# Graph network: two attention layers and a tensor product over edges

A Trainium2 kernel in Tile, and a series of changes to it. Each change is traced through the code, then its result is given.

`gnn_kernel` loads the edge lists into SBUF, builds per-group tables such as `FG`, `LG` and `SEL`, scales the weights into `wm`, and reduces eight columns of tests in `bad` to one `flag`. `sorted_path` takes edges in groups of `U` = 4 tiles of 128: GpSimd gathers node rows by indirect DMA, VectorE builds one-hot tiles, and TensorE uses them to sum messages by node in PSUM. A partial sum that runs over into the next group is carried by a matmul with a column of `SEL`. `sums` does the tensor product on four planes of `M` and stores rows in `out_d`, and `nodes_out` adds those rows to the node rows `xt`. Pools with a fixed number of slots per tag hold the tiles, and the framework derives the waits from each tile's reads and writes.

## The inputs

The reference program's inputs, by name, type and shape:

~~~text
x: float32 [12500, 128]
src: int32 [200000]
dst: int32 [200000]
edge_attr_9: float32 [200000, 9]
edge_weight: float32 [200000]
L0_gnn_Wq1: float32 [128, 128]
L0_gnn_bq1: float32 [128]
L0_gnn_Wk1: float32 [128, 128]
L0_gnn_bk1: float32 [128]
L0_gnn_Wv1: float32 [128, 128]
L0_gnn_bv1: float32 [128]
L0_gnn_We1: float32 [1, 128]
L0_gnn_Ws1: float32 [128, 128]
L0_gnn_bs1: float32 [128]
L0_gnn_Wq2: float32 [128, 128]
L0_gnn_bq2: float32 [128]
L0_gnn_Wk2: float32 [128, 128]
L0_gnn_bk2: float32 [128]
L0_gnn_Wv2: float32 [128, 128]
L0_gnn_bv2: float32 [128]
L0_gnn_We2: float32 [1, 128]
L0_gnn_Ws2: float32 [128, 128]
L0_gnn_bs2: float32 [128]
L1_gnn_w0: float32 [32, 1, 32]
L1_gnn_w1: float32 [32, 1, 32]
L1_gnn_w2: float32 [32, 1, 32]
L1_gnn_w3: float32 [32, 1, 32]
L1_gnn_w4: float32 [32, 1, 32]
~~~

## The kernel

This version passes the check below. Parts that the changes do not touch are left out, as marked.

~~~python
import math
from contextlib import ExitStack
import concourse.bass as bass
import concourse.tile as tile
from concourse import mybir
from concourse.bass import ds
from concourse.masks import make_identity
from concourse._compat import with_exitstack
F32 = mybir.dt.float32
BF16 = mybir.dt.bfloat16
I32 = mybir.dt.int32
AF = mybir.ActivationFunctionType
OP = mybir.AluOpType
AX = mybir.AxisListType
P = 128
U = 4
UNROLL = 2
BIG = 1.0e30
BG = 8
FAR = 1.0e6
EPS = 1e-05
def general_path(ctx: ExitStack, tc: tile.TileContext, x, src, dst, edge_attr, edge_weight, conv1, conv2, tpw, out,
                 srcI, dstF, ewF):
    nc = tc.nc
    N, D = x.shape
    E = src.shape[0]
    H, C = 4, D // 4
    NW = -(-N // P)
    NT = -(-E // P)
    NG = -(-NT // P)
    TP = NG * P
    assert D == P and NT + U <= TP
    LASTN = N - (NW - 1) * P
    FULLT = E // P
    TAIL = E - FULLT * P
    CW = C + 2
    QD = D + H
    cpool = ctx.enter_context(tc.tile_pool(name="consts", bufs=1))
    dram = ctx.enter_context(tc.tile_pool(name="dram", bufs=1, space=bass.MemoryType.DRAM))
    psum = ctx.enter_context(tc.tile_pool(name="psum", bufs=1, space=bass.MemoryType.PSUM))
    kv1_d = dram.tile([NW * P, 2 * D], F32, name="kv1_d")
    kv2_d = dram.tile([NW * P, 2 * D], F32, name="kv2_d")
    h_d = dram.tile([NW * P, D], F32, name="h_d")
    ident = cpool.tile([P, P], F32, name="ident")
    make_identity(nc, ident)
    identb = cpool.tile([P, P], BF16, name="identb")
    nc.vector.tensor_copy(identb, ident)
    iota = cpool.tile([P, P], F32, name="iota")
    nc.gpsimd.iota(iota, pattern=[[1, P]], base=0, channel_multiplier=0, allow_small_or_imprecise_dtypes=True)
    negbig = cpool.tile([P, 1], F32, name="negbig")
    nc.vector.memset(negbig, -BIG)
    eps = cpool.tile([P, 1], F32, name="eps")
    nc.vector.memset(eps, EPS)
    xst = ExitStack()
    X = xst.enter_context(tc.tile_pool(name="xs", bufs=1)).tile([P, NW, D], F32, name="X")
    x_d = dram.tile([NW * P, D], F32, name="x_d")
# ... lines 57 to 61 left out
    tab = cpool.tile([1, 2, P], I32, name="tab")
    def load_rows(t, dram_ap, g):
        a, b = g * P, min((g + 1) * P, FULLT)
        nc.sync.dma_start(t[0:b - a, :], dram_ap[a * P:b * P].rearrange("(t e) -> t e", e=P))
        if b < (g + 1) * P and TAIL:
            nc.sync.dma_start(t[b - a:b - a + 1, 0:TAIL], dram_ap[b * P:E].rearrange("(o e) -> o e", o=1))
    with tc.tile_pool(name="eprep", bufs=2) as ep:
        mn = ep.tile([P, NG], F32, name="mn", bufs=1)
        mx = ep.tile([P, NG], F32, name="mx", bufs=1)
        for g in range(NG):
            last = g == NG - 1
            di = ep.tile([P, P], I32, name="di")
            df = ep.tile([P, P], F32, name="df")
# ... lines 75 to 79 left out
            if last:
                lt = ep.tile([P, P], F32, name="lt")
# ... lines 82 to 84 left out
        mnT = ep.tile([P, TP], F32, name="mnT", bufs=1)
        mxT = ep.tile([P, TP], F32, name="mxT", bufs=1)
        for g in range(NG):
            for t, m in ((mnT, mn), (mxT, mx)):
                pt = psum.tile([P, P], F32, name="ot")
                nc.tensor.transpose(pt, m[:, g:g + 1].to_broadcast([P, P]), ident)
                nc.scalar.copy(t[:, g * P:(g + 1) * P], pt)
        w0 = ep.tile([P, 2], F32, name="w0", bufs=1)
        nc.gpsimd.iota(w0, pattern=[[P - 1, 2]], base=0, channel_multiplier=P, allow_small_or_imprecise_dtypes=True)
        tt = ep.tile([P, TP], F32, name="tt", bufs=1)
# ... lines 95 to 98 left out
        rng = ep.tile([P, 4], F32, name="rng", bufs=1)
# ... lines 100 to 109 left out
        for j, c in ((0, 0), (1, 2)):
            pt = psum.tile([1, P], F32, name="ot")
# ... lines 112 to 116 left out
    for li, (Wq, bq, Wk, bk, Wv, bv, We, Ws, bs) in enumerate((conv1, conv2)):
        wt = cpool.tile([P, 4, D], F32, name=f"W{li}")
        bt = cpool.tile([P, 4, D], F32, name=f"B{li}")
# ... lines 120 to 122 left out
        wet = cpool.tile([P, D], F32, name=f"We{li}")
# ... lines 124 to 129 left out
    def layernorm_pass(rs, write):
        with tc.tile_pool(name="ln", bufs=3) as lp:
            st = lp.tile([P, NW, 6], F32, name="st", bufs=1)
            mv = lp.tile([P, NW, 2], F32, name="mv", bufs=1)
# ... lines 134 to 142 left out
    with tc.tile_pool(name="big", bufs=1) as bp:
        Q = bp.tile([P, NW, QD], F32, name="Q")
        nrm = bp.tile([P, NW, 2], F32, name="nrm")
        def times(pool, h, w_, n):
            pt = psum.tile([P, P], F32, name="ot")
            nc.tensor.transpose(pt, h, ident)
            hT = pool.tile([P, P], F32, name="hT")
            nc.scalar.copy(hT, pt)
            pp = psum.tile([P, n, D], F32, name="qd", bufs=2)
            nc.tensor.matmul(pp.rearrange("p a b -> p (a b)"), hT, w_, start=True, stop=True)
            return pp
        def project(pool, li, h, wi, kv_rows):
            n = 3 + li
            pp = times(pool, h, W[li][:, 0:n, :].rearrange("p a b -> p (a b)"), n)
            kv = pool.tile([P, 2, D], F32, name="kvw")
            nc.vector.tensor_add(kv, pp[:, 1:3, :], Bi[li][:, 1:3, :])
            nc.sync.dma_start(kv_rows, kv.rearrange("p a b -> p (a b)"))
            q = pool.tile([P, QD], F32, name="qn")
            nc.vector.tensor_add(q[:, 0:D], pp[:, 0, :], Bi[li][:, 0, :])
            qe = pool.tile([P, D], F32, name="qe")
# ... lines 163 to 165 left out
            if li == 1:
                s = pool.tile([P, D], F32, name="sn")
                nc.vector.tensor_add(s, pp[:, 3, :], Bi[li][:, 3, :])
                nc.vector.tensor_add(wi(X), s, wi(X))
        def first(lp, w, r, b):
            h = lp.tile([P, D], F32, name="h")
            nc.scalar.activation(h, X[:, w, :], AF.Relu, bias=b, scale=r)
            project(lp, 0, h, lambda t: t[:, w, :], kv1_d[w * P:(w + 1) * P, :])
        layernorm_pass(nrm, first)
        def conv(li, kv_d, finish):
            with ExitStack() as st:
                wp = st.enter_context(tc.tile_pool(name=f"conv{li}", bufs=1))
                qw = wp.tile([P, QD], F32, name="qw")
                iw = wp.tile([P, P], F32, name="iw")
                m = wp.tile([P, H], F32, name="m")
                acc = wp.tile([P, H, CW], F32, name="acc")
                base = wp.tile([P, 1], F32, name="base")
                sp = st.enter_context(tc.tile_pool(name=f"stages{li}", bufs=1))
                nc.vector.memset(base, 0.0)
                with tc.For_i(0, NW, 1) as w:
                    nc.scalar.copy(qw, Q[:, ds(w, 1), :].rearrange("p a b -> p (a b)"))
                    nc.vector.tensor_scalar(iw, iota, base, None, op0=OP.add)
                    nc.vector.tensor_scalar(base, base, float(P), None, op0=OP.add)
                    nc.vector.memset(m, -BIG)
                    nc.vector.memset(acc, 0.0)
                    t0 = nc.values_load(tab[0:1, 0, ds(w, 1)], min_val=0, max_val=NT - 1)
                    ns = nc.values_load(tab[0:1, 1, ds(w, 1)], min_val=0, max_val=-(-NT // U))
                    stages = conv_stages(wp, lambda i: nc.snap(t0 + i * U, min_val=0, max_val=NT - 1), kv_d, qw, iw, m, acc)
                    tc.For_i_pipelined(stages, 0, ns, 1, pool=sp, unroll=UNROLL)
                    finish(wp, w, m, acc)
        def conv_stages(wp, tile_of, kv_d, qw, iw, m, acc):
            def load(pipe, i):
# ... lines 198 to 209 left out
                O = pipe.intermediate_tile([P, U, P], F32, name="O")
                for u in range(U):
                    nc.vector.tensor_scalar(O[:, u, :], iw, dd[:, u:u + 1], None, op0=OP.is_equal)
                po = psum.tile([P, U, P], F32, name="ot")
                for u in range(U):
                    nc.tensor.transpose(po[:, u, :], O[:, u, :], ident)
                OT = pipe.intermediate_tile([P, U, P], F32, name="OT")
# ... lines 217 to 220 left out
            def add_up(pipe, i, prev):
                kv, ew, O, OT, neg = prev
                prod = wp.tile([P, U, D], F32, name="prod", bufs=2)
                al = wp.tile([P, U, H], F32, name="al", bufs=2)
                ae = wp.tile([P, U, H], F32, name="ae", bufs=2)
                for g in range(0, U, 2):
                    pq = psum.tile([P, 2, 256], F32, name="qd", bufs=2)
# ... lines 228 to 235 left out
                mt = wp.tile([P, U // 2, H], F32, name="mt", bufs=2)
                for g in range(0, U, 2):
                    pb = psum.tile([P, 2, H, P], F32, name="bb", bufs=2)
# ... lines 239 to 246 left out
                mo = wp.tile([P, H], F32, name="mo", bufs=2)
# ... lines 248 to 250 left out
                corr = wp.tile([P, H], F32, name="corr", bufs=2)
                nc.vector.tensor_sub(corr, mo, m)
                nc.scalar.activation(corr, corr, AF.Exp)
                pm = psum.tile([P, U, H], F32, name="sm")
# ... lines 255 to 257 left out
                msg = wp.tile([P, U, H, CW], F32, name="msg", bufs=2)
# ... lines 259 to 263 left out
                pa = psum.tile([P, H, CW], F32, name="sm")
# ... lines 265 to 270 left out
        def conv_out(wp, li, acc):
            r = wp.tile([P, H, 1], F32, name="r")
            nc.vector.tensor_scalar(r, acc[:, :, C:C + 1], 1e-30, None, op0=OP.max)
            nc.vector.reciprocal(r, r)
            o = wp.tile([P, H, C + 2], F32, name="o")
            nc.vector.tensor_mul(o, acc, r.to_broadcast([P, H, CW]))
            y = wp.tile([P, H, C], F32, name="y")
# ... lines 278 to 280 left out
        def finish1(wp, w, m, acc):
            y = conv_out(wp, 0, acc)
            wi = lambda t: t[:, ds(w, 1), :].rearrange("p a b -> p (a b)")
            nw_ = wp.tile([P, 2], F32, name="nw")
            nc.vector.tensor_copy(nw_, wi(nrm))
            h0 = wp.tile([P, D], F32, name="h0")
            nc.scalar.activation(h0, wi(X), AF.Relu, bias=nw_[:, 1:2], scale=nw_[:, 0:1])
            ps = times(wp, h0, W[0][:, 3, :], 1)
            h1 = wp.tile([P, D], F32, name="h1")
            nc.vector.tensor_add(h1, y, Bi[0][:, 3, :])
            nc.vector.tensor_add(h1, h1, ps[:, 0, :])
            project(wp, 1, h1, wi, kv2_d[ds(w * P, P), :])
        def finish2(wp, w, m, acc):
            y = conv_out(wp, 1, acc)
            wi = lambda t: t[:, ds(w, 1), :].rearrange("p a b -> p (a b)")
            nc.vector.tensor_add(wi(X), y, wi(X))
        conv(0, kv1_d, finish1)
        conv(1, kv2_d, finish2)
    def second(lp, w, r, b):
        h = lp.tile([P, D], F32, name="h")
        nc.scalar.activation(h[:, 0:32], X[:, w, 0:32], AF.Relu, bias=b, scale=r)
        nc.scalar.activation(h[:, 32:128].rearrange("p (i c) -> p i c", i=3),
                             X[:, w, 32:128].rearrange("p (c i) -> p i c", i=3), AF.Relu, bias=b, scale=r)
        nc.sync.dma_start(h_d[w * P:(w + 1) * P, :], h)
    with tc.tile_pool(name="nrm2", bufs=1) as np_:
        layernorm_pass(np_.tile([P, NW, 2], F32, name="nrm2"), second)
    nc.sync.dma_start(x_d[:, :].rearrange("(w p) d -> p w d", p=P), X)
    xst.close()
    NB = 13
    NC = -(-NB // 4)
    RB = (NB - 4 * (NC - 1)) * 32
# ... lines 312 to 316 left out
    with ExitStack() as st:
        NS = 13
        eap = st.enter_context(tc.tile_pool(name="ea", bufs=1))
        ea = eap.tile([P, NS, TP], F32, name="ea")
        tmap = {4: (2, 6), 5: (1, 3), 7: (5, 7)}
        with tc.tile_pool(name="aprep", bufs=2) as ap_:
            for g in range(NG):
                rows = ap_.tile([P, P, 9], F32, name="rows")
# ... lines 325 to 333 left out
                for j0 in range(0, 9, 4):
                    n = min(4, 9 - j0)
                    pt = psum.tile([P, 4, P], F32, name="qd", bufs=2)
# ... lines 337 to 351 left out
        wp = st.enter_context(tc.tile_pool(name="tp", bufs=1))
        wl = wp.tile([P, NC, mul], F32, name="wl")
        WB = wp.tile([P, NC, D], F32, name="WB")
# ... lines 355 to 360 left out
        iw = wp.tile([P, P], F32, name="iw3")
        acc = wp.tile([P, NC, P], F32, name="acc3")
        base = wp.tile([P, 1], F32, name="base3")
        nc.vector.memset(base, 0.0)
        sp = st.enter_context(tc.tile_pool(name="stages", bufs=1))
        def tp_stages(tile_of):
            def load(pipe, i):
# ... lines 368 to 379 left out
                O = pipe.intermediate_tile([P, U, P], F32, name="O")
# ... lines 381 to 383 left out
            def add_up(pipe, i, prev):
                hg, sh, O = prev
                M = wp.tile([P, U, NB * 32], F32, name="M", bufs=2)
# ... lines 387 to 393 left out
                tm = wp.tile([P, 2, U, 3, mul], F32, name="tm", bufs=1)
# ... lines 395 to 400 left out
                pg = psum.tile([P, NC, P], F32, name="qd", bufs=2)
# ... lines 402 to 409 left out
        with tc.For_i(0, NW, 1) as w:
# ... lines 411 to 417 left out
            py = psum.tile([P, D], F32, name="sm")
# ... lines 419 to 421 left out
            xw = wp.tile([P, D], F32, name="xw")
# ... lines 423 to 426 left out
AHEAD = 4
CHAIN = 4
SLACK = 3
KW = 7
MIX = 352
def batch_sizes(ngr):
    return [min(BG, ngr - g) for g in range(0, ngr, BG)]
def window_steps(nw, ngr):
    return [min(math.ceil(ngr * math.sqrt((w + 1) / nw)) + SLACK, ngr) for w in range(nw)]
def query_steps(nw, ngr):
    sizes, out, e = batch_sizes(ngr), [], -1
    for n in sizes:
        e += n
        out += [e + 6, e + 8]
    return {KW + k: s for k, s in enumerate(out[:nw - KW])}
class Shared:
    pass
def sorted_path(ctx: ExitStack, tc: tile.TileContext, sh_: Shared, x, edge_attr, out):
    nc = tc.nc
    N, D = x.shape
    E = edge_attr.shape[0]
    H, C = 4, D // 4
    NW = -(-N // P)
    NT = -(-E // P)
    NGR = -(-NT // U)
    LASTN = N - (NW - 1) * P
    FULLT, TAIL = E // P, E % P
    CW = C + 2
    SW = H * CW
    QD = D + H
    AW = QD + 2 * D
    GE = U * P
    LF = sh_.seg_d.shape[1]
    SQ = 2 * BG + 1
    r3 = math.sqrt(1.0 / 3.0)
    LAG = BG + CHAIN
    sizes = batch_sizes(NGR)
    NB = len(sizes)
# ... lines 465 to 473 left out
    dram = ctx.enter_context(tc.tile_pool(name="fdram", bufs=1, space=bass.MemoryType.DRAM))
    xs_d = dram.tile([NW * P, D], F32, name="fxs")
    x2_d = dram.tile([NW * P, D], F32, name="fx2")
    hm_d = dram.tile([NW * P, MIX], F32, name="fhm")
    sum_d = [dram.tile([NW * P + P, SW], F32, name=f"fsum{i}") for i in range(2)]
    out_d = dram.tile([NW * P + P, D], F32, name="fout")
    SPE = mybir.EngineType.SP
    window = lambda t, w: t[w * P:(w + 1) * P, :]
    npsum = ctx.enter_context(tc.tile_pool(name="fpsum", bufs=1, space=bass.MemoryType.PSUM))
    iob = npsum.tile([P, P], F32, name="iob")
# ... lines 484 to 486 left out
    def bases(*where):
        _, v = nc.values_load_multi_w_load_instructions(
            sh_.bases[0:1, where[0]:where[-1] + 1], engines=[SPE], min_val=0, max_val=N - 1,
            skip_runtime_bounds_check_because="the list is in order here, its first node is 0 and its last below N")
        return v
    def one_hot(pool, g, hot_bufs=LAG + 2):
        O = pool.tile([P, U, P], F32, name="O", bufs=hot_bufs)
        nc.vector.tensor_tensor(O, iob[:, None, :].to_broadcast([P, U, P]),
                                REL[:, g * U:(g + 1) * U, None].to_broadcast([P, U, P]), op=OP.is_equal)
        return O
    def gather(t, rows, g):
        for u in range(U):
            nc.gpsimd.indirect_dma_start(
                out=t[:, u, :], out_offset=None, in_=rows[:, :],
                in_offset=bass.IndirectOffsetOnAxis(ap=srcI[:, g * U + u:g * U + u + 1], axis=0))
    def node_mean(pool, li, A):
        A4 = A.rearrange("p (h c) -> p h c", c=CW)
        r = pool.tile([P, H, 1], F32, name="r", bufs=2)
# ... lines 505 to 507 left out
        y = pool.tile([P, D], F32, name="y", bufs=3)
# ... lines 509 to 512 left out
    def node_transposed(pool, nd, h):
        nc.tensor.transpose(nd[:, 0:P], h, ident)
        hT = pool.tile([P, P], F32, name="hT", bufs=3)
        nc.scalar.copy(hT, nd[:, 0:P])
        return hT
    def load_x(t, w):
        if w < NW - 1:
            nc.sync.dma_start(t, window(x, w))
        else:
            nc.vector.memset(t, 0.0)
            nc.sync.dma_start(t[0:LASTN, :], x[w * P:N, :])
    def nodes_asked(pool, nd, w):
        st = {}
        def load():
            st["x"] = pool.tile([P, D], F32, name="xq", bufs=2)
            load_x(st["x"], w)
        def turn():
            st["h"] = pool.tile([P, D], F32, name="hq", bufs=2)
            nc.scalar.activation(st["h"], st["x"], AF.Relu, bias=sh_.RS[:, 1, w:w + 1], scale=sh_.RS[:, 0, w:w + 1])
            nc.tensor.transpose(nd[:, 0:P], st["h"], ident)
            st["hT"] = pool.tile([P, P], F32, name="hqT", bufs=2)
            nc.scalar.copy(st["hT"], nd[:, 0:P])
        def project():
            nc.tensor.matmul(nd[:, 0:QD + D], st["hT"], sh_.WQ, start=True, stop=True)
        def evict():
            st["q"] = pool.tile([P, QD + D], F32, name="qs", bufs=2)
            nc.vector.tensor_add(st["q"], nd[:, 0:QD + D], sh_.BQ)
        def store():
            nc.sync.dma_start(window(q_d[0], w), st["q"][:, 0:QD])
            nc.sync.dma_start(window(s1_d, w), st["q"][:, QD:QD + D])
        return [(-6, "load", load), (-2, "late", turn), (-1, "early", project), (-1, "late", evict), (0, "store", store)]
    def nodes_between(pool, nd, w):
        A = pool.tile([P, SW], F32, name="A", bufs=4)
        s1 = pool.tile([P, D], F32, name="s1", bufs=4)
        xt = pool.tile([P, D], F32, name="xt", bufs=5)
        st = {}
        def load():
            nc.sync.dma_start(A, window(sum_d[0], w))
            nc.sync.dma_start(s1, window(s1_d, w))
            load_x(xt, w)
        def mean():
            h = node_mean(pool, 0, A)
            nc.vector.tensor_add(h, h, s1)
            nc.vector.tensor_add(xt, xt, sh_.BS)
            st["h"] = h
        def turn():
            st["hT"] = node_transposed(pool, nd, st["h"])
        def skip():
            nc.tensor.matmul(nd[:, 0:D], st["hT"], sh_.WS, start=True, stop=True)
            nc.vector.tensor_add(xt, xt, nd[:, 0:D])
        def project():
            nc.tensor.matmul(nd[:, 0:AW], st["hT"], sh_.WA, start=True, stop=True)
        def evict():
            st["qkv"] = pool.tile([P, AW], F32, name="qkv", bufs=3)
            nc.vector.tensor_add(st["qkv"], nd[:, 0:AW], sh_.BA)
        def store():
            nc.sync.dma_start(window(kv_d[1], w), st["qkv"][:, QD:AW])
            nc.sync.dma_start(window(q_d[1], w), st["qkv"][:, 0:QD])
            nc.sync.dma_start(window(xs_d, w), xt)
        return [(0, "load", load), (1, "late", mean), (2, "late", turn), (3, "early", skip), (3, "late", project),
                (4, "early", evict), (5, "load", store)]
    def nodes_mixed(pool, nd, w):
        A = pool.tile([P, SW], F32, name="A", bufs=4)
        xt = pool.tile([P, D], F32, name="xt", bufs=5)
        mv = pool.tile([P, 2], F32, name="mv", bufs=4)
        st = {}
        def load():
            nc.sync.dma_start(A, window(sum_d[1], w))
            nc.sync.dma_start(xt, window(xs_d, w))
        def mean():
            y = node_mean(pool, 1, A)
            nc.vector.tensor_add(xt, xt, y)
            b = pool.tile([P, 6], F32, name="st", bufs=2)
            nc.vector.bn_stats(b, xt)
            nc.vector.bn_aggr(mv, b)
            nc.scalar.activation(mv[:, 1:2], mv[:, 1:2], AF.Sqrt, bias=eps)
        def scale_():
            nc.vector.reciprocal(mv[:, 1:2], mv[:, 1:2])
            nb = pool.tile([P, 1], F32, name="nb", bufs=2)
            nc.vector.tensor_scalar(nb, mv[:, 0:1], mv[:, 1:2], -1.0, op0=OP.mult, op1=OP.mult)
            st["h"] = pool.tile([P, D], F32, name="s1", bufs=4)
            nc.scalar.activation(st["h"], xt, AF.Relu, bias=nb, scale=mv[:, 1:2])
        def turn():
            st["hT"] = node_transposed(pool, nd, st["h"])
        def project():
            nc.tensor.matmul(nd[:, 0:MIX], st["hT"], wm, start=True, stop=True)
        def evict():
            st["mix"] = pool.tile([P, AW], F32, name="qkv", bufs=3)
            nc.scalar.copy(st["mix"][:, 0:MIX], nd[:, 0:MIX])
        def store():
            nc.sync.dma_start(window(hm_d, w), st["mix"][:, 0:MIX])
            nc.sync.dma_start(window(x2_d, w), xt)
        return [(0, "load", load), (1, "late", mean), (2, "early", scale_), (2, "late", turn), (3, "late", project),
                (4, "early", evict), (5, "load", store)]
    def nodes_out(pool, ps, w):
        xt = pool.tile([P, D], F32, name="xt", bufs=3)
        nc.sync.dma_start(xt, window(x2_d, w))
        ot = pool.tile([P, D], F32, name="ot", bufs=3)
        nc.sync.dma_start(ot, window(out_d, w))
        nc.vector.tensor_add(xt, xt, ot)
        n = P if w < NW - 1 else LASTN
        return lambda: nc.sync.dma_start(out[w * P:w * P + n, :], xt[0:n, :])
    def conv(li):
        pool = ctx_l.enter_context(tc.tile_pool(name=f"fc{li}", bufs=1))
        ps = ctx_l.enter_context(tc.tile_pool(name=f"fcp{li}", bufs=1, space=bass.MemoryType.PSUM))
        wb = ps.tile([P, 512], F32, name="wb")
        pp, sm = wb[:, 0:U * BG * H].rearrange("p (u g h) -> p u g h", u=U, h=H), wb[:, 128:512]
        nd = ps.tile([P, 512], F32, name="nd")
        ab = ps.tile([P, 512], F32, name="ab")
        before = pool.tile([1, H], F32, name="before", bufs=2)
        nc.vector.memset(before, -BIG)
        cur = {"before": before}
        qws, kvs, Os, OTs, pqs, ALs, segs, accs, bst = {}, {}, {}, {}, {}, {}, {}, {}, {}
        kv4 = lambda t, a: t[:, :, a:a + D].rearrange("p u (h c) -> p u h c", h=H)
        def fetch_q(g, base):
            qws[g] = pool.tile([P, QD], F32, name="qw", bufs=AHEAD + 2)
            nc.sync.dma_start(qws[g], q_d[li][ds(base, P), :])
        def fetch_segments(j):
            segs[j] = []
            for k in range(3):
                n = GE + 1 if k == 0 else GE
                t = pool.tile([BG * H, GE + 1], F32, name=f"seg{k}")
                nc.sync.dma_start(t[0:sizes[j] * H, 0:n], bass.AP(
# ... lines 636 to 638 left out
        def fetch_kv(g):
            kvs[g] = pool.tile([P, U, 2 * D], F32, name="kv", bufs=LAG + 6)
            gather(kvs[g], kv_d[li], g)
        def query(g):
            pqs[g] = ps.tile([P, U, 256], F32, name="pq")
            OT, qw = OTs.pop(g), qws.pop(g)
            for u in range(U):
                nc.tensor.matmul(pqs[g][:, u, 0:QD], OT[:, u, :], qw, start=True, stop=True)
        def messages(g):
            j = batch_of[g]
            i, kv = g - starts[j], kvs.pop(g)
            if i == 0 and g:
                carried = pool.tile([P, H, CW], F32, name="carried")
                nc.vector.tensor_mul(carried, accs[g - 1], bst[j]["cf"][:, :, None].to_broadcast([P, H, CW]))
                accs[g - 1] = carried
            msg = pool.tile([P, U, H, CW], F32, name="msg", bufs=2)
# ... lines 655 to 658 left out
        def hot(g):
            Os[g] = one_hot(pool, g)
        def turn(g):
            po = ps.tile([P, U, P], F32, name="po")
            for u in range(U):
                nc.tensor.transpose(po[:, u, :], Os[g][:, u, :], ident)
            OTs[g] = pool.tile([P, U, P], F32, name="OT", bufs=2)
            nc.scalar.copy(OTs[g], po)
        def sum_up(g, msg):
            O = Os.pop(g)
            pa = ps.tile([P, SW], F32, name="pa")
# ... lines 670 to 675 left out
            accs[g] = pool.tile([P, H, CW], F32, name="acc", bufs=4)
            nc.scalar.copy(accs[g].rearrange("p h c -> p (h c)"), pa)
        def store_sums(g, base):
            nc.sync.dma_start(sum_d[li][ds(base, P), :], accs[g].rearrange("p h c -> p (h c)"))
        def scores(g):
            j = batch_of[g]
            i = g - starts[j]
            if i == 0:
                ALs[j] = pool.tile([P, U, BG, H], F32, name="AL", bufs=2)
            pq = pqs.pop(g)
            prod = pool.tile([P, U, H, C + 1], F32, name="prod", bufs=2)
# ... lines 687 to 691 left out
        E_ = H * SQ
        def tops_turn(j):
            n, AL = sizes[j], ALs.pop(j)
            aT = ab[0:BG * H, :]
            for u in range(U):
                nc.tensor.transpose(aT[0:n * H, u * P:(u + 1) * P], AL[:, u, 0:n, :].rearrange("p g h -> p (g h)"), ident)
            bst[j] = {"aT": aT}
        def tops_scan(j):
            b, R, seg = bst[j], sizes[j] * H, segs[j]
            top = pool.tile([BG * H, GE], F32, name="top", bufs=2)
            nc.vector.tensor_tensor_scan(top[0:R], seg[0][0:R, 0:GE], b["aT"][0:R], -BIG, op0=OP.add, op1=OP.max)
            tops = pool.tile([BG * H, GE], F32, name="tops")
# ... lines 704 to 707 left out
            b["pen"] = pool.tile([1, H, SQ], F32, name="pen", bufs=2)
            nc.scalar.copy(b["pen"], PEN[:, j:j + 1, :].to_broadcast([1, H, SQ]))
        def ends_turn(j):
            R = sizes[j] * H
            for k, c in ((0, 0), (1, GE - 1)):
                nc.tensor.transpose(sm[0:1, k * 32:k * 32 + R], bst[j]["tops"][0:R, c:c + 1], ident[0:R, 0:R])
        def ends_chain(j):
            b, n = bst[j], sizes[j]
            pen = flat(b["pen"])
            ch = pool.tile([1, H, SQ], F32, name="ch", bufs=2)
# ... lines 718 to 723 left out
            c1 = pool.tile([1, H, SQ], F32, name="c1", bufs=2)
            nc.vector.tensor_tensor_scan(flat(c1), pen, flat(ch), -BIG, op0=OP.add, op1=OP.max)
            c2 = pool.tile([1, H, SQ], F32, name="c2", bufs=2)
# ... lines 727 to 729 left out
            cf = pool.tile([1, H], F32, name="cf", bufs=2)
            nc.vector.tensor_sub(cf, ch[:, :, 0], c2[:, :, 0])
            cur["before"] = pool.tile([1, H], F32, name="before", bufs=2)
            nc.vector.tensor_copy(cur["before"], c2[:, :, 2 * n])
            b["c3"] = pool.tile([1, 2, BG, H], F32, name="c3", bufs=2)
# ... lines 735 to 738 left out
        def ends_back(j):
# ... lines 740 to 744 left out
            b["ends"] = pool.tile([BG * H, 2], F32, name="ends", bufs=2)
            nc.scalar.copy(b["ends"][0:n * H], sm[0:n * H, 64:66])
            b["cf"] = pool.tile([P, H], F32, name="cfb", bufs=2)
# ... lines 748 to 756 left out
        def weights_back(j):
            n = sizes[j]
            for u in range(U):
                nc.tensor.transpose(pp[:, u, 0:n, :].rearrange("p g h -> p (g h)"),
                                    bst[j]["top"][0:n * H, u * P:(u + 1) * P], ident[0:n * H, 0:n * H])
# ... lines 762 to 764 left out
        def run(s, place):
            for f in plan.get((s, place), []):
                f()
# ... lines 768 to 772 left out
        with tc.manual_schedule():
            for s in range(-AHEAD, last):
                m = s - LAG
                ended = [ends_at.get(s - k) for k in range(6)]
                if m == NGR:
                    spare = ps.tile([P, U, 256], F32, name="pq").rearrange("p (w u) c -> p w (u c)", w=2)
# ... lines 779 to 830 left out
    NS = 12
    slot = {0: 4, 1: 9, 2: 10, 3: 11, 4: 2, 5: 1, 6: 6, 7: 5, 8: 7}
    with tc.tile_pool(name="tp", bufs=1) as pool, \
            tc.tile_pool(name="tpp", bufs=1, space=bass.MemoryType.PSUM) as ps:
        BT = BG * U
        st = {"acc": None}
        num_of, held = {}, {}
        def numbers(j):
            nt, t0 = sizes[j] * U, starts[j] * U
            rows = pool.tile([BT, P, 9], F32, name="rows", bufs=2)
# ... lines 841 to 848 left out
            sh = ps.tile([P, NS, BT], F32, name="sh", bufs=2)
            for c in range(9):
                nc.tensor.transpose(sh[:, slot[c], 0:nt], rows[0:nt, :, c], ident[0:nt, 0:nt])
            d4 = pool.tile([P, BT], F32, name="d4", bufs=2)
            s0 = pool.tile([P, BT], F32, name="s0", bufs=2)
# ... lines 854 to 859 left out
        def load(g):
            hg = pool.tile([P, U, MIX], F32, name="hg", bufs=14)
            gather(hg, hm_d, g)
            held[g] = hg, one_hot(pool, g, 14)
        def sums(g):
            j = batch_of[g]
            i, (sh, s0), (hg, O) = g - starts[j], num_of[j], held.pop(g)
            M = pool.tile([P, U, 4, P], F32, name="M", bufs=3)
            for u in range(U):
                nc.scalar.activation(M[:, u, 0, :], hg[:, u, 0:P], AF.Copy, scale=s0[:, i * U + u:i * U + u + 1])
            num = lambda a, b, s: sh[:, a:b:s, i * U:(i + 1) * U].rearrange("p s u -> p u s")[:, :, :, None] \
                .to_broadcast([P, U, 3, 32])
            wk = lambda t: t.rearrange("p u (w k) -> p u k w", k=3)
            nc.vector.tensor_mul(M[:, :, 1:4, 0:32], hg[:, :, 160:256].rearrange("p u (i w) -> p u i w", i=3),
                                 num(9, 12, 1))
            nc.vector.tensor_mul(wk(M[:, :, 2, 32:P]), hg[:, :, None, 128:160].to_broadcast([P, U, 3, 32]),
                                 num(9, 12, 1))
            for r, (a, b, s) in enumerate(((0, 3, 1), (1, 6, 2), (2, 9, 3))):
                f = hg[:, :, None, 256 + 32 * r:288 + 32 * r].to_broadcast([P, U, 3, 32])
                if r == 0:
                    nc.vector.tensor_mul(wk(M[:, :, 1, 32:P]), f, num(a, b, s))
                else:
                    tm = ps.tile([P, U, 96], F32, name="tm", bufs=2)
                    nc.vector.tensor_mul(wk(tm), f, num(a, b, s))
                    nc.vector.tensor_add(M[:, :, 1, 32:P], M[:, :, 1, 32:P], tm)
            pa = ps.tile([P, D], F32, name="pa", bufs=2)
            for u in range(U):
                if u == U - 1 and g:
                    nc.tensor.matmul(pa[0:1, :], SEL[:, g:g + 1], st["acc"], start=False, stop=False)
                for c in (0, 3, 1, 2):
                    n = D if c < 3 else 32
                    nc.tensor.matmul(pa[:, 0:n], O[:, u, :], M[:, u, c, 0:n], start=(u == 0 and c == 0),
                                     stop=(u == U - 1 and c == 2))
            st["acc"] = pool.tile([P, D], F32, name="acc", bufs=4)
            nc.scalar.copy(st["acc"], pa)
            b, = bases(2 * g)
            nc.sync.dma_start(out_d[ds(b, P), :], st["acc"])
        late = []
        with tc.manual_schedule(engines={SPE}):
            for s in range(-AHEAD, NGR + 1):
                if 0 <= s + AHEAD < NGR and s + AHEAD in starts:
                    numbers(batch_of[s + AHEAD])
                while late:
# ... lines 903 to 913 left out
def gnn_kernel(ctx: ExitStack, tc: tile.TileContext, x, src, dst, edge_attr, edge_weight, conv1, conv2, tpw, out):
    nc = tc.nc
    N, D = x.shape
    E = src.shape[0]
    H, C = 4, D // 4
    NW = -(-N // P)
    NT = -(-E // P)
    NG = -(-NT // P)
    TP = NG * P
    NGR = -(-NT // U)
    GP = TP // U
    FULLT, TAIL = E // P, E % P
    CW = C + 2
    SW = H * CW
    QD = D + H
    AW = QD + 2 * D
    LASTN = N - (NW - 1) * P
    LAG = BG + CHAIN
    SQ = 2 * BG + 1
# ... lines 933 to 936 left out
    NB = len(sizes)
    assert NT + U <= TP and NW % KW == 0 and D == P and GP <= 512
    sh_ = Shared()
    cp = ctx.enter_context(tc.tile_pool(name="edges", bufs=1))
    dram = ctx.enter_context(tc.tile_pool(name="edged", bufs=1, space=bass.MemoryType.DRAM))
    srcI = sh_.srcI = cp.tile([P, TP], I32, name="srcI")
    REL = sh_.REL = cp.tile([P, TP], F32, name="REL")
    EW = sh_.EW = cp.tile([P, TP, 2], F32, name="EW")
    FG = cp.tile([P, GP], F32, name="FG")
    flag = cp.tile([1, 1], I32, name="flag")
    sh_.seg_d = seg_d = dram.tile([3, TP * P], F32, name="seg_d")
    kv_d = sh_.kv_d = [dram.tile([NW * P, 2 * D], F32, name=f"fkv{i}") for i in range(2)]
    q_d = sh_.q_d = [dram.tile([NW * P + P, QD], F32, name=f"fq{i}") for i in range(2)]
    s1_d = sh_.s1_d = dram.tile([NW * P, D], F32, name="fs1")
    rows_of = lambda t, a: t[a * P:(a + KW) * P, :].rearrange("(w p) c -> p w c", p=P)
    ident = sh_.ident = cp.tile([P, P], F32, name="fident")
    iota = sh_.iota = cp.tile([P, P], F32, name="fiota")
    ones = sh_.ones = cp.tile([1, P], F32, name="fones")
    eps = sh_.eps = cp.tile([P, 1], F32, name="feps")
    zero = sh_.zero = cp.tile([P, SW], F32, name="fzero")
    pidx = cp.tile([P, 1], F32, name="fpidx")
    make_identity(nc, ident)
# ... lines 959 to 961 left out
    WKV = cp.tile([P, 2 * D], F32, name="WKV")
    BKV = cp.tile([P, 2 * D], F32, name="BKV")
    WQ = sh_.WQ = cp.tile([P, QD + D], F32, name="WQ")
    BQ = sh_.BQ = cp.tile([P, QD + D], F32, name="BQ")
    WA = sh_.WA = cp.tile([P, AW], F32, name="WA")
    BA = sh_.BA = cp.tile([P, AW], F32, name="BA")
    WS = sh_.WS = cp.tile([P, D], F32, name="WS")
    BS = sh_.BS = cp.tile([P, D], F32, name="BS")
    WE = sh_.WE = [cp.tile([P, D], F32, name=f"WE{i}") for i in range(2)]
    wm = sh_.wm = cp.tile([P, MIX], F32, name="wm")
    RS = sh_.RS = cp.tile([P, 2, NW], F32, name="RS")
    SEL = sh_.SEL = cp.tile([P, NGR], F32, name="fSEL")
    PEN = sh_.PEN = cp.tile([1, NB, SQ], F32, name="fPEN")
    base2 = sh_.bases = cp.tile([1, 2 * (NGR + LAG + AHEAD + 2)], I32, name="bases")
    with tc.tile_pool(name="eprep", bufs=1) as ep, tc.tile_pool(name="n0", bufs=3) as npool, \
            tc.tile_pool(name="eps", bufs=2, space=bass.MemoryType.PSUM) as ps, \
            tc.tile_pool(name="egs", bufs=1, space=bass.MemoryType.PSUM) as gs:
        last = (NG - 1) * P
        def rows(name, dram_ap, dtype, fill):
            t = ep.tile([P, NG, P], dtype, name=name)
# ... lines 982 to 988 left out
        def load_x(a):
            t = npool.tile([P, KW, D], F32, name="xt")
# ... lines 991 to 999 left out
        lastI = ep.tile([P, 1], I32, name="lastI")
# ... lines 1001 to 1014 left out
        dF = ep.tile([P, NG, P], F32, name="dF")
        dB = ep.tile([P, NG, P], F32, name="dB")
        sg = ep.tile([P, 3, NG, P], F32, name="sg")
        pick = ep.tile([P, 4, P], F32, name="pick")
        all1 = ep.tile([P, P], F32, name="all1")
        gi = ep.tile([P, NGR], F32, name="gi")
        LG = ep.tile([P, GP], F32, name="LG")
        lastF = ep.tile([P, 1], F32, name="lastF")
        bad = ep.tile([P, 8], F32, name="bad")
        near = gs.tile([P, 3, NG], F32, name="near")
        nearB = ep.tile([P, 3, NG], F32, name="nearB")
        def constants():
            nc.gpsimd.memset(all1, 1.0)
            nc.gpsimd.memset(pick[:, 2:4, :], 0.0)
            nc.gpsimd.tensor_copy(pick[:, 0, :].rearrange("p (q u) -> p q u", u=U),
                                  ident[:, 0:P:U, None].to_broadcast([P, P // U, U]))
            nc.gpsimd.tensor_copy(pick[:, 1, :].rearrange("p (q u) -> p q u", u=U),
                                  ident[:, U - 1:P:U, None].to_broadcast([P, P // U, U]))
            nc.gpsimd.tensor_copy(pick[:, 2, 1:P], ident[:, 0:P - 1])
            nc.gpsimd.tensor_copy(pick[:, 3, 0:1], ident[:, P - 1:P])
            nc.gpsimd.iota(gi, pattern=[[1, NGR]], base=0, channel_multiplier=0, allow_small_or_imprecise_dtypes=True)
            nc.gpsimd.iota(iota, pattern=[[1, P]], base=0, channel_multiplier=0, allow_small_or_imprecise_dtypes=True)
            nc.gpsimd.iota(pidx, pattern=[[0, 1]], base=0, channel_multiplier=1, allow_small_or_imprecise_dtypes=True)
            nc.gpsimd.memset(ones, 1.0)
            nc.gpsimd.memset(zero, 0.0)
        @then
        def _():
            nc.vector.tensor_copy(dF, dI)
            nc.tensor.matmul(near[:, 0, :], pick[:, 0, :], dF[:, :, 0], start=True, stop=True)
            nc.tensor.matmul(near[:, 1, :], pick[:, 1, :], dF[:, :, P - 1], start=True, stop=True)
            nc.tensor.matmul(near[:, 2, :], pick[:, 2, :], dF[:, :, P - 1], start=True, stop=False)
            nc.tensor.matmul(near[:, 2, 1:NG], pick[:, 3, :], dF[:, 0:NG - 1, P - 1], start=False, stop=True)
            for t, e, k in ((FG, 0, 0), (LG, P - 1, U - 1)):
                own = ep.tile([P, NG, q], F32, name="own", bufs=2)
                nc.vector.tensor_tensor(own, dF[:, :, e:e + 1].to_broadcast([P, NG, q]),
                                        ident[:, None, k:P:U].to_broadcast([P, NG, q]), op=OP.mult)
                pt = gs.tile([P, GP], F32, name="fl")
                nc.tensor.matmul(pt, all1, own.rearrange("p a q -> p (a q)"), start=True, stop=True)
                nc.scalar.copy(t, pt)
            nc.vector.tensor_copy(lastF, lastI)
            nc.vector.tensor_copy(LG[:, NGR - 1:NGR], lastF)
            nc.vector.tensor_sub(SEL[:, 1:NGR], FG[:, 1:NGR], FG[:, 0:NGR - 1])
            nc.vector.memset(bad, 0.0)
            nc.vector.tensor_reduce(bad[:, 2:3], SEL[:, 1:NGR], AX.X, OP.max)
            nc.vector.tensor_scalar(bad[:, 2:3], bad[:, 2:3], -float(P), None, op0=OP.add)
        put = lambda k: nc.sync.dma_start(seg_d[k, :].rearrange("(a p e) -> p a e", p=P, e=P), sg[:, k])
        @then
        def _():
            nc.vector.tensor_scalar(dB, dF, BIG, None, op0=OP.mult)
            nc.vector.tensor_scalar(nearB, near, BIG, None, op0=OP.mult)
            nc.vector.tensor_sub(sg[:, 0, :, 1:P], dB[:, :, 0:P - 1], dB[:, :, 1:P])
            nc.vector.tensor_sub(sg[:, 0, :, 0], nearB[:, 2, :], dB[:, :, 0])
            put(0)
        do(lambda: nc.gpsimd.tensor_sub(sg[:, 1], nearB[:, 0, :, None].to_broadcast([P, NG, P]), dB))
        do(lambda: put(1))
        do(lambda: nc.gpsimd.tensor_sub(sg[:, 2], dB, nearB[:, 1, :, None].to_broadcast([P, NG, P])))
        do(lambda: put(2))
        def by_tiles(a):
            n = min(4, NG - a)
            c = slice(a * P, (a + n) * P)
            for r in (dF, sI, eW):
                if r is sI:
                    sF = ep.tile([P, 4, P], F32, name="sF", bufs=2)
                    nc.vector.tensor_copy(sF[:, 0:n, :], sI[:, a:a + n, :])
                pt = ps.tile([P, 4, P], F32, name="pt")
                for k in range(n):
                    nc.tensor.transpose(pt[:, k, :], sF[:, k, :] if r is sI else r[:, a + k, :], ident)
                v = pt[:, 0:n, :].rearrange("p a e -> p (a e)")
                if r is dF:
                    g = slice(a * q, (a + n) * q)
                    nc.vector.tensor_sub(REL[:, c].rearrange("p (g u) -> p g u", u=U),
                                         v.rearrange("p (g u) -> p g u", u=U),
                                         FG[:, g, None].to_broadcast([P, n * q, U]))
                elif r is sI:
                    nc.scalar.copy(srcI[:, c], v)
                else:
                    nc.scalar.copy(EW[:, c, 1], v)
        for a in range(0, NG, 4):
            then(lambda a=a: by_tiles(a))
        t = ep.tile([P, 2, NGR], F32, name="t")
        worst = lambda k, v: nc.vector.tensor_reduce(bad[:, k:k + 1], v, AX.X, OP.max)
        @then
        def _():
            nc.vector.tensor_reduce(bad[:, 0:1], sg[:, 0], AX.XY, OP.max)
            nc.vector.tensor_sub(t[:, 0, :], LG[:, 0:NGR], FG[:, 0:NGR])
            worst(1, t[:, 0, :])
            nc.vector.tensor_scalar(bad[:, 1:2], bad[:, 1:2], -float(P - 1), None, op0=OP.add)
            nc.vector.tensor_copy(bad[:, 3:4], FG[:, 0:1])
            nc.vector.tensor_scalar(bad[:, 4:5], FG[:, NGR - 1:NGR], -1.0, float(N - P), op0=OP.mult, op1=OP.add)
            nc.vector.tensor_scalar(bad[:, 5:6], lastF, -float(N - 1), None, op0=OP.add)
        @then
        def _():
            f = math.sqrt(NW * P) / NGR
            nc.vector.tensor_scalar(t[:, 0, :], gi, f, -SLACK * f, op0=OP.mult, op1=OP.add)
            nc.vector.tensor_mul(t[:, 1, SLACK:NGR], t[:, 0, SLACK:NGR], t[:, 0, SLACK:NGR])
            nc.vector.tensor_sub(t[:, 1, SLACK:NGR], t[:, 1, SLACK:NGR], FG[:, SLACK:NGR])
            worst(6, t[:, 1, SLACK:NGR])
            asks = sorted(query_steps(NW, NGR).values())
            ready = [KW + sum(s <= g - AHEAD for s in asks) for g in range(NGR)]
            n = ready.index(NW) if NW in ready else NGR
            lead = min(r - 0.25 * g for g, r in enumerate(ready[0:n]))
            nc.vector.scalar_tensor_tensor(t[:, 0, 0:n], gi[:, 0:n], -0.25 * P, FG[:, 0:n], op0=OP.mult, op1=OP.add)
            worst(7, t[:, 0, 0:n])
            nc.vector.tensor_scalar(bad[:, 7:8], bad[:, 7:8], P * (1.0 - lead), None, op0=OP.add)
            worst(0, bad)
            pt = ps.tile([P, 4, P], F32, name="pt")
            nc.tensor.transpose(pt[0:1, 0, :], bad[:, 0:1], ident)
            nc.vector.tensor_reduce(bad[0:1, 1:2], pt[0:1, 0, :], AX.X, OP.max)
            nc.vector.tensor_single_scalar(flag, bad[0:1, 1:2], 0.0, op=OP.is_gt)
        tms = [ep.tile([P, D], F32, name=f"tmw{k}") for k in range(4)]
        def weigh_q(k, t, we):
            nc.gpsimd.tensor_scalar(t[:, 0:D], t[:, 0:D], scale, None, op0=OP.mult)
            nc.gpsimd.tensor_mul(tms[k], t[:, 0:D], we)
            nc.vector.tensor_reduce(t[:, D:QD], tms[k].rearrange("p (h c) -> p h c", h=H), AX.X, OP.add)
# ... lines 1129 to 1136 left out
        v = ep.tile([1, NGR, 2], F32, name="pf")
# ... lines 1138 to 1157 left out
        w0 = ep.tile([32, 2, 32], F32, name="w0")
        w1 = ep.tile([P, 3, 3, 32], F32, name="w1")
# ... lines 1160 to 1162 left out
        for i in range(3):
            for k in range(3):
                nc.sync.dma_start(w1[32 + i:P:3, i, k, :], tpw[2 + k].rearrange("u o w -> u (o w)"))
        for j, (c0, f) in enumerate(((0, n0), (128, n1 * r3))):
            do(lambda j=j, c0=c0, f=f: nc.gpsimd.tensor_scalar(wm[0:32, c0:c0 + 32], w0[:, j, :], f * avg, None, op0=OP.mult))
        for i in range(3):
            for k, to, f in ((0, wm[:, 32 + i:P:3], n1 * r3), (1, wm[:, 160 + 32 * i:192 + 32 * i], n0 * r3),
                             (2, wm[:, 256 + 32 * i:288 + 32 * i], n1 * r10)):
                do(lambda i=i, k=k, to=to, f=f: nc.gpsimd.tensor_scalar(to, w1[:, i, k, :], f * avg, None, op0=OP.mult))
        whole = lambda t: t.rearrange("p w c -> p (w c)")
        hT0 = ep.tile([P, KW, P], F32, name="hT0")
        def normalized(a):
# ... lines 1175 to 1177 left out
            st = npool.tile([P, KW, 6], F32, name="st", bufs=2)
            mv = npool.tile([P, KW, 2], F32, name="mv", bufs=2)
# ... lines 1180 to 1187 left out
            hT = npool.tile([P, KW, P], F32, name="hT", bufs=2) if a else hT0
            for b, n in ((0, 4), (4, 3)):
                pt = ps.tile([P, 4, P], F32, name="pt")
# ... lines 1191 to 1194 left out
        def keys(a, hT):
            kv = npool.tile([P, KW, 2 * D], F32, name="kvn", bufs=2)
            for w in range(KW):
                r = RS[:, 0, a + w:a + w + 1]
                pj = ps.tile([P, 2 * D], F32, name="pj", bufs=3)
# ... lines 1200 to 1207 left out
        def queries():
            qs = ep.tile([P, KW, QD + D], F32, name="qs")
            for w in range(KW):
                pj = ps.tile([P, QD + D], F32, name="pj", bufs=3)
# ... lines 1212 to 1244 left out
_CONV = ['Wq', 'bq', 'Wk', 'bk', 'Wv', 'bv', 'We', 'Ws', 'bs']
_INS = ['x', 'src', 'dst', 'edge_attr_9', 'edge_weight'] + [f'L0_gnn_{n}{l}' for l in (1, 2) for n in _CONV] \
    + [f'L1_gnn_w{k}' for k in range(5)]
def kernel(**inputs):
# ... lines 1249 to 1255 left out
    for name in _INS:
        a = _np.ascontiguousarray(inputs[name])
        arrays[f"in_{name}_dram"] = a
        args[name] = nc.dram_tensor(f"in_{name}_dram", a.shape, _mybir.dt.from_np(a.dtype), kind="ExternalInput").ap()
    out = nc.dram_tensor("out_0_dram", inputs["x"].shape, _mybir.dt.float32, kind="ExternalOutput").ap()
# ... lines 1261 to 1267 left out
~~~

## The check

Each version is built for the chip and then run in the instruction-level simulator with its race detector on. The run must end, and the outputs must be finite and agree with the reference within bounds. A version can fail by a data race (a PSUM bank conflict among them), a semaphore race, a deadlock, NaN or inf, wrong values, a read of memory that it has not written, or a refusal by the build. The simulator fills memory that was never written with NaN and refuses most reads of bytes that still belong to an earlier tile. Tile gives a tile its slot at its first write; tiles of one tag take their slots in the order in which the code first writes them, while other ready work may be reordered; a deadlock over slots is found when the kernel is built.

## Change 1, to the kernel above

~~~diff
--- before.py
+++ after.py
@@ -1020,7 +1020,6 @@
         gi = ep.tile([P, NGR], F32, name="gi")
         LG = ep.tile([P, GP], F32, name="LG")
         lastF = ep.tile([P, 1], F32, name="lastF")
-        bad = ep.tile([P, 8], F32, name="bad")
         near = gs.tile([P, 3, NG], F32, name="near")
         nearB = ep.tile([P, 3, NG], F32, name="nearB")
         def constants():
@@ -1054,9 +1053,6 @@
             nc.vector.tensor_copy(lastF, lastI)
             nc.vector.tensor_copy(LG[:, NGR - 1:NGR], lastF)
             nc.vector.tensor_sub(SEL[:, 1:NGR], FG[:, 1:NGR], FG[:, 0:NGR - 1])
-            nc.vector.memset(bad, 0.0)
-            nc.vector.tensor_reduce(bad[:, 2:3], SEL[:, 1:NGR], AX.X, OP.max)
-            nc.vector.tensor_scalar(bad[:, 2:3], bad[:, 2:3], -float(P), None, op0=OP.add)
         put = lambda k: nc.sync.dma_start(seg_d[k, :].rearrange("(a p e) -> p a e", p=P, e=P), sg[:, k])
         @then
         def _():
@@ -1091,6 +1087,7 @@
                     nc.scalar.copy(EW[:, c, 1], v)
         for a in range(0, NG, 4):
             then(lambda a=a: by_tiles(a))
+        bad = ep.tile([P, 8], F32, name="bad")
         t = ep.tile([P, 2, NGR], F32, name="t")
         worst = lambda k, v: nc.vector.tensor_reduce(bad[:, k:k + 1], v, AX.X, OP.max)
         @then
@@ -1166,7 +1163,7 @@
         for j, (c0, f) in enumerate(((0, n0), (128, n1 * r3))):
             do(lambda j=j, c0=c0, f=f: nc.gpsimd.tensor_scalar(wm[0:32, c0:c0 + 32], w0[:, j, :], f * avg, None, op0=OP.mult))
         for i in range(3):
-            for k, to, f in ((0, wm[:, 32 + i:P:3], n1 * r3), (1, wm[:, 160 + 32 * i:192 + 32 * i], n0 * r3),
+            for k, to, f in ((0, wm[:, 32 + 32 * i:64 + 32 * i], n1 * r3), (1, wm[:, 160 + 32 * i:192 + 32 * i], n0 * r3),
                              (2, wm[:, 256 + 32 * i:288 + 32 * i], n1 * r10)):
                 do(lambda i=i, k=k, to=to, f=f: nc.gpsimd.tensor_scalar(to, w1[:, i, k, :], f * avg, None, op0=OP.mult))
         whole = lambda t: t.rearrange("p w c -> p (w c)")
~~~

The change moves the tile `bad` further down, drops its memset and the column 2 test on `SEL`, and writes the first block of `wm` to 32 adjacent columns per component instead of every third column. Two things are to be checked: whether every column of `bad` that `worst(0, bad)` reads has been written, and whether the column order of `wm` matches the order that `sums` gives columns 32 to 127.

`worst = lambda k, v: nc.vector.tensor_reduce(bad[:, k:k + 1], v, AX.X, OP.max)` called as `worst(0, bad)` reads all eight columns of `bad` on 128 partitions. The lines that stay write column 0 by the reduce of `sg[:, 0]`, column 1 by `worst(1, t[:, 0, :])`, columns 3, 4 and 5 from `FG` and `lastF`, and columns 6 and 7 by `worst`. Column 2 had three writers: the memset, the reduce of `SEL[:, 1:NGR]` and the addition of `-float(P)`. The diff deletes all three, so seven of eight columns are written and `worst(0, bad)` reads a column of `bad` that holds nothing.

`wm` now puts component `i`, index w at column 32 + 32i + w. `sums` views the same columns through `"p u (w k) -> p u k w"`, so its index is 32 + 3w + k: column 33 is component 0 in one and component 1 in the other. That second fault spoils values, which are compared only after the run ends. The refused read of `bad` ends the run first.

Verdict: it reads memory that it has not written, or goes out of bounds.

Result: the version read memory that it had not written, or went out of bounds.

~~~text
RuntimeError: Attempt to read data for sbuf tensor bad_149 (id: 47) accessed memory that's partially uninitialized
~~~

## Change 2, to the kernel above

This one passes the check and is taken as given; later changes start from it.

~~~diff
--- before.py
+++ after.py
@@ -1020,7 +1020,6 @@
         gi = ep.tile([P, NGR], F32, name="gi")
         LG = ep.tile([P, GP], F32, name="LG")
         lastF = ep.tile([P, 1], F32, name="lastF")
-        bad = ep.tile([P, 8], F32, name="bad")
         near = gs.tile([P, 3, NG], F32, name="near")
         nearB = ep.tile([P, 3, NG], F32, name="nearB")
         def constants():
@@ -1054,9 +1053,6 @@
             nc.vector.tensor_copy(lastF, lastI)
             nc.vector.tensor_copy(LG[:, NGR - 1:NGR], lastF)
             nc.vector.tensor_sub(SEL[:, 1:NGR], FG[:, 1:NGR], FG[:, 0:NGR - 1])
-            nc.vector.memset(bad, 0.0)
-            nc.vector.tensor_reduce(bad[:, 2:3], SEL[:, 1:NGR], AX.X, OP.max)
-            nc.vector.tensor_scalar(bad[:, 2:3], bad[:, 2:3], -float(P), None, op0=OP.add)
         put = lambda k: nc.sync.dma_start(seg_d[k, :].rearrange("(a p e) -> p a e", p=P, e=P), sg[:, k])
         @then
         def _():
@@ -1091,14 +1087,18 @@
                     nc.scalar.copy(EW[:, c, 1], v)
         for a in range(0, NG, 4):
             then(lambda a=a: by_tiles(a))
+        bad = ep.tile([P, 8], F32, name="bad")
         t = ep.tile([P, 2, NGR], F32, name="t")
         worst = lambda k, v: nc.vector.tensor_reduce(bad[:, k:k + 1], v, AX.X, OP.max)
         @then
         def _():
+            nc.vector.memset(bad, 0.0)
             nc.vector.tensor_reduce(bad[:, 0:1], sg[:, 0], AX.XY, OP.max)
             nc.vector.tensor_sub(t[:, 0, :], LG[:, 0:NGR], FG[:, 0:NGR])
             worst(1, t[:, 0, :])
             nc.vector.tensor_scalar(bad[:, 1:2], bad[:, 1:2], -float(P - 1), None, op0=OP.add)
+            worst(2, SEL[:, 1:NGR])
+            nc.vector.tensor_scalar(bad[:, 2:3], bad[:, 2:3], -float(P), None, op0=OP.add)
             nc.vector.tensor_copy(bad[:, 3:4], FG[:, 0:1])
             nc.vector.tensor_scalar(bad[:, 4:5], FG[:, NGR - 1:NGR], -1.0, float(N - P), op0=OP.mult, op1=OP.add)
             nc.vector.tensor_scalar(bad[:, 5:6], lastF, -float(N - 1), None, op0=OP.add)
~~~

## Change 3, on top of change 2

~~~diff
--- before.py
+++ after.py
@@ -609,7 +609,9 @@
         nc.sync.dma_start(xt, window(x2_d, w))
         ot = pool.tile([P, D], F32, name="ot", bufs=3)
         nc.sync.dma_start(ot, window(out_d, w))
-        nc.vector.tensor_add(xt, xt, ot)
+        nc.vector.tensor_add(xt[:, 0:32], xt[:, 0:32], ot[:, 0:32])
+        x1 = xt[:, 32:P].rearrange("p (w k) -> p k w", k=3)
+        nc.vector.tensor_add(x1, x1, ot[:, 32:P].rearrange("p (k w) -> p k w", k=3))
         n = P if w < NW - 1 else LASTN
         return lambda: nc.sync.dma_start(out[w * P:w * P + n, :], xt[0:n, :])
     def conv(li):
@@ -622,6 +624,7 @@
         before = pool.tile([1, H], F32, name="before", bufs=2)
         nc.vector.memset(before, -BIG)
         cur = {"before": before}
+        rows = {}
         qws, kvs, Os, OTs, pqs, ALs, segs, accs, bst = {}, {}, {}, {}, {}, {}, {}, {}, {}
         kv4 = lambda t, a: t[:, :, a:a + D].rearrange("p u (h c) -> p u h c", h=H)
         def fetch_q(g, base):
~~~

The change splits the addition in `nodes_out` into columns 0 to 31 and a rearranged view of columns 32 to 127, and adds an empty dictionary `rows` in `conv`. Two things are to be checked: whether the two additions update every column of `xt` exactly once, and whether the rows that `sums` stores in `out_d` hold columns 32 to 127 with the component as the outer index.

`xt[:, 0:32]` is the target of the first addition, and `x1`, the view of `xt[:, 32:P]`, that of the second. They hold 32 and 3·32 = 96 columns, disjoint, and `x1` is input and output at the same addresses. Each of the 128 columns is therefore updated once. `rows = {}` is a Python dictionary and issues no instruction.

The second addition pairs `xt` column 32 + 3w + k with `ot` column 32 + 32k + w. `ot` is loaded from `out_d`, which `sums` fills with `st["acc"]`, a straight copy of `pa`. Plane 0 of `M` is `hg[:, u, 0:P]` scaled per edge, whose weights lie at `wm[:, 32 + i:P:3]`, so component i, index w is column 32 + 3w + i. Planes 1 and 2 use `wk`, `"p u (w k) -> p u k w"`, the same index.

The component is thus the inner index in `out_d`. Column 33 of `xt` (w = 0, k = 1) receives column 64 of `ot` (w = 10, k = 2). The two indices agree only where 2w = 31k, at columns 32 and 127. The other 94 columns of each output row get another column's sum.

Verdict: it gives wrong values.

Result: the version gave wrong values.

~~~text
output 0 (12500, 128): relative error 7.510e-01 (under 2e-2 is asked for); farthest at (0, 92): -13.874876976013184 for 15.692566871643066
~~~

## Change 4, on top of change 2

~~~diff
--- before.py
+++ after.py
@@ -869,29 +869,26 @@
                 nc.scalar.activation(M[:, u, 0, :], hg[:, u, 0:P], AF.Copy, scale=s0[:, i * U + u:i * U + u + 1])
             num = lambda a, b, s: sh[:, a:b:s, i * U:(i + 1) * U].rearrange("p s u -> p u s")[:, :, :, None] \
                 .to_broadcast([P, U, 3, 32])
-            wk = lambda t: t.rearrange("p u (w k) -> p u k w", k=3)
-            nc.vector.tensor_mul(M[:, :, 1:4, 0:32], hg[:, :, 160:256].rearrange("p u (i w) -> p u i w", i=3),
-                                 num(9, 12, 1))
-            nc.vector.tensor_mul(wk(M[:, :, 2, 32:P]), hg[:, :, None, 128:160].to_broadcast([P, U, 3, 32]),
+            each = lambda t: t.rearrange("p u (k w) -> p u k w", k=3)
+            nc.vector.tensor_mul(M[:, :, 1:4, 0:32], each(hg[:, :, 160:256]), num(9, 12, 1))
+            nc.vector.tensor_mul(each(M[:, :, 1, 32:P]), hg[:, :, None, 128:160].to_broadcast([P, U, 3, 32]),
                                  num(9, 12, 1))
             for r, (a, b, s) in enumerate(((0, 3, 1), (1, 6, 2), (2, 9, 3))):
                 f = hg[:, :, None, 256 + 32 * r:288 + 32 * r].to_broadcast([P, U, 3, 32])
-                if r == 0:
-                    nc.vector.tensor_mul(wk(M[:, :, 1, 32:P]), f, num(a, b, s))
+                to = M[:, :, min(2 + r, 3), 32:P]
+                if r < 2:
+                    nc.vector.tensor_mul(each(to), f, num(a, b, s))
                 else:
                     tm = ps.tile([P, U, 96], F32, name="tm", bufs=2)
-                    nc.vector.tensor_mul(wk(tm), f, num(a, b, s))
-                    nc.vector.tensor_add(M[:, :, 1, 32:P], M[:, :, 1, 32:P], tm)
-            pa = ps.tile([P, D], F32, name="pa", bufs=2)
+                    nc.vector.tensor_mul(each(tm), f, num(a, b, s))
+                    nc.vector.tensor_add(to, to, tm)
+            pa = ps.tile([P, 4, P], F32, name="pa", bufs=2)
             for u in range(U):
                 if u == U - 1 and g:
-                    nc.tensor.matmul(pa[0:1, :], SEL[:, g:g + 1], st["acc"], start=False, stop=False)
-                for c in (0, 3, 1, 2):
-                    n = D if c < 3 else 32
-                    nc.tensor.matmul(pa[:, 0:n], O[:, u, :], M[:, u, c, 0:n], start=(u == 0 and c == 0),
-                                     stop=(u == U - 1 and c == 2))
+                    nc.tensor.matmul(pa[0:1, 0, :], SEL[:, g:g + 1], st["acc"], start=False, stop=False)
+                nc.tensor.matmul(pa, O[:, u, :], M[:, u], start=(u == 0), stop=(u == U - 1))
             st["acc"] = pool.tile([P, D], F32, name="acc", bufs=4)
-            nc.scalar.copy(st["acc"], pa)
+            nc.vector.tensor_reduce(st["acc"], pa.rearrange("p j c -> p c j"), AX.X, OP.add)
             b, = bases(2 * g)
             nc.sync.dma_start(out_d[ds(b, P), :], st["acc"])
         late = []
@@ -945,6 +942,7 @@
     FG = cp.tile([P, GP], F32, name="FG")
     flag = cp.tile([1, 1], I32, name="flag")
     sh_.seg_d = seg_d = dram.tile([3, TP * P], F32, name="seg_d")
+    sh_.rel_d = rel_d = dram.tile([TP * P], BF16, name="rel_d")
     kv_d = sh_.kv_d = [dram.tile([NW * P, 2 * D], F32, name=f"fkv{i}") for i in range(2)]
     q_d = sh_.q_d = [dram.tile([NW * P + P, QD], F32, name=f"fq{i}") for i in range(2)]
     s1_d = sh_.s1_d = dram.tile([NW * P, D], F32, name="fs1")
~~~

The change lays out `M` by component, accumulates four planes of `pa` with one matmul per tile, sums the planes with a reduce, and adds a DRAM tile `rel_d`. Two things are to be checked: whether every element of `M` and `pa` is written before it is read, and whether all four planes use one column order that agrees with `wm` and with what `nodes_out` adds to `xt`.

`M[:, u, 0, :]` is filled by the activation, and `M[:, :, 1:4, 0:32]` by one product. Columns 32 to 127 of plane 1 come from `hg[:, :, None, 128:160]`. `min(2 + r, 3)` sends r = 0 to plane 2 and r = 1 to plane 3, and r = 2 is added to plane 3 through `tm`. All 512 values per tile are written. `pa` is 4·128·4 = 2048 bytes, one bank by the Trainium skill's page "PSUM — Partial Sum Buffer". The matmul of u = 0 covers it with `start`, so the later ones and the carry into row 0 of plane 0 accumulate.

Plane 0 takes `hg[:, u, 0:P]`, whose weights stand at `wm[:, 32 + i:P:3]`: component i, index w is column 32 + 3w + i. Planes 1 to 3 go through `each`, `"p u (k w) -> p u k w"`: column 32 + 32k + w. At column 33 plane 0 holds w = 0, k = 1, while the others hold w = 1, k = 0.

The reduce over `j` adds these unlike terms, and `nodes_out` adds the row to `xt` column by column. The orders agree only at columns 32 and 127, so the other 94 get wrong sums.

Verdict: it gives wrong values.

Result: the version gave wrong values.

~~~text
output 0 (12500, 128): relative error 6.254e-01 (under 2e-2 is asked for); farthest at (0, 40): -17.25103187561035 for 14.925210952758789
~~~
